# A change to a kernel

A Trainium2 kernel in Tile for eight cores. Each change is traced through the code before it is run; then its result is given, and at the end why.

## The inputs

From the reference program:

~~~python
kernel_name = 'mk_xattn_ffn_d1_seqx_r4_665f51'
~~~

The reference program's inputs, by name, type and shape, before any split over the cores:

~~~text
x: bfloat16 [16, 256, 256]
ctx_1024: bfloat16 [16, 256, 256]
L0_xattn_Wq: bfloat16 [256, 256]
L0_xattn_bq: bfloat16 [256]
L0_xattn_Wk: bfloat16 [256, 256]
L0_xattn_bk: bfloat16 [256]
L0_xattn_Wv: bfloat16 [256, 256]
L0_xattn_bv: bfloat16 [256]
L0_ffn_Wg: bfloat16 [256, 8]
L0_ffn_W1: bfloat16 [8, 256, 1024]
L0_ffn_b1: bfloat16 [8, 1024]
L0_ffn_W2: bfloat16 [8, 1024, 256]
L0_ffn_b2: bfloat16 [8, 256]
~~~

## The kernel

This version passes the check below.

~~~python
from contextlib import ExitStack
import concourse.bass as bass
import concourse.tile as tile
from concourse import mybir
from concourse.libnrt import get_dma_mask_from_physical, logical_to_physical_core_id, CoreAddress
from concourse.masks import make_identity
BF = mybir.dt.bfloat16
F32 = mybir.dt.float32
I32 = mybir.dt.int32
ALU = mybir.AluOpType
ACT = mybir.ActivationFunctionType
AX = mybir.AxisListType
NT = 4
D = 256
NE = 8
FF = 1024
NJ = 8
KSEL = 1024
IC = 3
FILL = 7
ITERS = 8
NC_ = 8
CAP = 96
MERGED = 5
EARLY = 3
BLOCKS = ((0, 2), (1, 3))
GROUPS = [list(range(8))]
def input_shard_spec():
    c = ("core_a", "core_b", "hbm")
    return {"x": (c, None, None), "ctx_1024": (c, None, None)}
def kernel(tc, ins, outs):
    nc = tc.nc
    x, ctx = ins["x"], ins["ctx_1024"]
    out = outs[0]
    with (
        tc.sbuf_pool(name="const", bufs=1) as cp,
        tc.sbuf_pool(name="work", bufs=2) as wp,
        tc.psum_pool(name="ps", bufs=1) as pp,
        ExitStack() as stack,
    ):
        xs = cp.tile([128, NT, D], BF, name="xs")
        cs = cp.tile([128, NT, D], BF, name="cs")
        wq = cp.tile([128, 2, D], BF, name="wq")
        wk = cp.tile([128, 2, D], BF, name="wk")
        wv = cp.tile([128, 2, D], BF, name="wv")
        bq = cp.tile([128, 2], BF, name="bq")
        bk = cp.tile([128, 2], BF, name="bk")
        bvb = cp.tile([128, D], BF, name="bvb")
        wg = cp.tile([128, 2, NE], BF, name="wg")
        b1 = cp.tile([128, NE, NJ], BF, name="b1")
        b2r = cp.tile([128, NE, D], BF, name="b2r")
        w1 = [cp.tile([128, 2, FF], BF, name=f"w1_{e}") for e in range(NE)]
        w2 = [cp.tile([128, NJ, D], BF, name=f"w2_{e}") for e in range(NE)]
        nc.scalar.preload_act_table_set("natural_log_exp_and_others")
        warm = cp.tile([128, 512], BF, name="warm")
        nc.vector.memset(warm[:], 0.0)
        eps = cp.tile([128, 1], F32, name="eps")
        nc.vector.memset(eps[:], 1e-5)
        nc.sync.dma_start(out=xs[:], in_=x.rearrange("b (s p) d -> p (b s) d", s=2))
        nc.scalar.dma_start(out=cs[:].rearrange("p (b s) d -> p b s d", s=2), in_=ctx.rearrange("b (p s) d -> p b s d", s=2))
        nc.sync.dma_start(out=wk[:], in_=ins["L0_xattn_Wk"].rearrange("(k p) e -> p k e", p=128))
        nc.scalar.dma_start(out=wq[:], in_=ins["L0_xattn_Wq"].rearrange("(k p) e -> p k e", p=128))
        nc.sync.dma_start(out=bk[:], in_=ins["L0_xattn_bk"].rearrange("(p m) -> p m", m=2))
        nc.scalar.dma_start(out=bq[:], in_=ins["L0_xattn_bq"].rearrange("(p m) -> p m", m=2))
        nc.sync.dma_start(out=wv[:], in_=ins["L0_xattn_Wv"].rearrange("(k p) e -> p k e", p=128))
        nc.sync.dma_start(out=wg[:], in_=ins["L0_ffn_Wg"].rearrange("(k p) e -> p k e", p=128))
        nc.sync.dma_start(out=bvb[:], in_=ins["L0_xattn_bv"][:].unsqueeze(0).broadcast_to((128, D)))
        nc.sync.dma_start(out=b1[:], in_=ins["L0_ffn_b1"].rearrange("e (p j) -> p e j", j=NJ))
        def load_expert(e, parts=2, after=None, which=(0, 1)):
            w1v = ins["L0_ffn_W1"][e].rearrange("(k p) f -> p k f", p=128)
            w2v = ins["L0_ffn_W2"][e].rearrange("(p j) d -> p j d", j=NJ)
            ds = []
            for w in which:
                dst, src = ((w1[e], w1v), (w2[e], w2v))[w]
                for i in range(parts):
                    c = slice(dst.shape[1] // parts * i, dst.shape[1] // parts * (i + 1))
                    ds.append(nc.sync.dma_start(out=dst[:, c], in_=src[:, c]))
            if after is not None:
                for d in ds:
                    follow(d, after)
        def follow(d, after):
            tc.add_manual_dep(d.ins, after.ins.name, mybir.DependencyInfo(mybir.DependencyClass.Sync, mybir.DependencyReason.DATA))
        for e in range(EARLY):
            load_expert(e, 1)
        load_expert(EARLY, 1, which=(0,))
        ident = cp.tile([128, 128], BF, name="ident")
        make_identity(nc, ident[:])
        ones_b = cp.tile([128, 128], BF, name="ones_b")
        nc.gpsimd.memset(ones_b[:], 1.0)
        upper = cp.tile([128, 128], BF, name="upper")
        nc.gpsimd.affine_select(out=upper[:], in_=ones_b[:], pattern=[[1, 128]], compare_op=ALU.is_gt,
                                fill=0.0, base=0, channel_multiplier=-1)
        iota1 = cp.tile([128, CAP], BF, name="iota1")
        nc.gpsimd.iota(iota1[:], pattern=[[1, CAP]], base=1, channel_multiplier=0, allow_small_or_imprecise_dtypes=True)
        slot = cp.tile([128, 1], F32, name="slot")
        nc.gpsimd.iota(slot[:], pattern=[[0, 1]], base=1, channel_multiplier=1, allow_small_or_imprecise_dtypes=True)
        pc = cp.tile([128, NE], I32, name="pc")
        nc.gpsimd.iota(pc[:], pattern=[[-1, NE]], base=0, channel_multiplier=1)
        steps = cp.tile([128, ITERS], F32, name="steps")
        for i in range(ITERS):
            nc.gpsimd.memset(steps[:, i:i + 1], 2.0 * float(NC_ + 1) ** -(i + 1))
        def pst(dt=F32, tag="mm", bufs=None):
            n = 512 if dt == F32 else 1024
            return pp.tile([128, n], dt, name=tag, tag=tag, bufs=bufs or {"mm": 3, "hid": 3, "tr": 1, "sm": 1}[tag])
        with tc.manual_schedule(engines={mybir.EngineType.PE, mybir.EngineType.Activation, mybir.EngineType.DVE}):
            wps = pst(tag="mm")
            for i in range(7):
                nc.tensor.matmul(wps[:], lhsT=warm[:, 0:128], rhs=warm[:], start=True, stop=True)
            def apply(src, dst, b, mv, r):
                for s in range(2):
                    nc.vector.tensor_scalar(dst[:, 2 * b + s, :], src[:, 2 * b + s, :], mv[:, s, 0:1], r[:, s:s + 1],
                                            op0=ALU.subtract, op1=ALU.mult)
            xn = cp.tile([128, NT, D], BF, name="xn")
            xnT = cp.tile([128, 2, 512], BF, name="xnT")
            ctxT = cp.tile([128, 2, 512], BF, name="ctxT")
            KT = cp.tile([128, 2, 512], BF, name="KT")
            QT = cp.tile([128, 2, 512], BF, name="QT")
            V = cp.tile([128, NT, D], BF, name="V")
            xb = cp.tile([128, NT, D], BF, name="xb")
            x1 = cp.tile([128, NT, D], F32, name="x1")
            y = cp.tile([128, NT, D], BF, name="y")
            yT = cp.tile([128, 2, 512], BF, name="yT")
            def tpair(src, b, tag):
                ps = pst(BF, tag)
                v = ps[:].rearrange("p (k c) -> p k c", k=2)
                for k in range(2):
                    for s in range(2):
                        nc.tensor.transpose(v[:, k, s * 128:s * 128 + 128], src[:, 2 * b + s, k * 128:(k + 1) * 128], ident[:])
                return v[:, :, 0:256]
            def stat2(src, b, engs="vv"):
                mv = wp.tile([128, 2, 2], F32, name="mv", bufs=4)
                sts = []
                for s in range(2):
                    st = wp.tile([128, 6], F32, name="st", bufs=4)
                    nc.vector.bn_stats(st[:], src[:, 2 * b + s, :])
                    sts.append(st)
                for s in range(2):
                    nc.vector.bn_aggr(mv[:, s, :], sts[s][:])
                return mv
            def fill(n, tag="sm"):
                ps = pst(tag=tag)
                for i in range(n):
                    nc.tensor.matmul(ps[:], lhsT=warm[:, 0:128], rhs=warm[:], start=True, stop=True)
            rem = cp.tile([128, NE], I32, name="rem")
            mask8 = cp.tile([128, NE], BF, name="mask8")
            cvec = cp.tile([128, 1], F32, name="cvec")
            nc.vector.tensor_scalar(rem[:], pc[:], 7, None, op0=ALU.bitwise_and)
            nc.vector.tensor_scalar(mask8[:], rem[:], 0, None, op0=ALU.is_equal)
            nc.vector.tensor_scalar(cvec[:], rem[:, 0:1], 1, None, op0=ALU.add)
            def proj(ps, w, src, b, m):
                for k in range(2):
                    nc.tensor.matmul(ps, lhsT=w[:, k, m::2], rhs=src[:, k, b * 256:(b + 1) * 256], start=(k == 0), stop=(k == 1))
            def evict_k(ps, b, m, act):
                dst = KT[:, m, b * 256:(b + 1) * 256]
                if act:
                    nc.scalar.activation(dst, ps, ACT.Identity, bias=bkf[:, m:m + 1])
                else:
                    nc.vector.tensor_scalar(dst, ps, bkf[:, m:m + 1], None, op0=ALU.add)
            def evict_q(ps, b, m, act):
                dst = QT[:, m, b * 256:(b + 1) * 256]
                if act:
                    nc.scalar.activation(dst, ps, ACT.Identity, bias=bqs[:, m:m + 1], scale=0.0625)
                else:
                    nc.vector.tensor_scalar(dst, ps, bqf[:, m:m + 1], 0.0625, op0=ALU.add, op1=ALU.mult)
            def rstd(r, var):
                nc.scalar.activation(r, var, ACT.Ln, bias=eps[:])
                nc.scalar.activation(r, r, ACT.Exp, scale=-0.5)
            rs = [wp.tile([128, 2], F32, name="rstd", bufs=4) for b in range(2)]
            P = [wp.tile([128, 2, 256], BF, name="P", bufs=2) for b in range(2)]
            PT = [wp.tile([128, 2, 256], BF, name="PT", bufs=2) for b in range(2)]
            sm = [wp.tile([128, 2], F32, name="sm", bufs=2) for b in range(2)]
            nm = [wp.tile([128, 2], F32, name="nm", bufs=2) for b in range(2)]
            rix = [wp.tile([128, 2], F32, name="ri", bufs=2) for b in range(2)]
            rng = cp.tile([128, 1], F32, name="rng")
            mv0 = []
            def normalize(b):
                if b == 0:
                    mv0.append(stat2(xs, 0))
                    rstd(rs[0][:], mv0[0][:, :, 1])
                    return
                mv = wp.tile([128, 2, 2], F32, name="mv", bufs=4)
                sts = [wp.tile([128, 6], F32, name="st", bufs=4) for s in range(2)]
                for s in range(2):
                    nc.vector.bn_stats(sts[s][:], xs[:, 2 + s, :])
                apply(xs, xn, 0, mv0[0], rs[0])
                for s in range(2):
                    nc.vector.bn_aggr(mv[:, s, :], sts[s][:])
                return mv
            def scores(b):
                v = pst(tag="hid")[:].rearrange("p (s c) -> p s c", s=2)
                for s in range(2):
                    t = 2 * b + s
                    for k in range(2):
                        nc.tensor.matmul(v[:, s, :], lhsT=QT[:, k, t * 128:(t + 1) * 128], rhs=KT[:, k, b * 256:(b + 1) * 256],
                                         start=(k == 0), stop=(k == 1))
                return v
            def values(b):
                ps = pst(tag="mm")
                for s in range(2):
                    t = 2 * b + s
                    for k in range(2):
                        nc.tensor.matmul(ps[:, s * D:(s + 1) * D], lhsT=ctxT[:, k, t * 128:(t + 1) * 128], rhs=wv[:, k, :],
                                         start=(k == 0), stop=(k == 1))
                return ps
            def exps(b, sc):
                for s in range(2):
                    nc.scalar.activation(P[b][:, s, :], sc[:, s, :], ACT.Exp, bias=nm[b][:, s:s + 1], accum_out=sm[b][:, s:s + 1])
            def p_transpose(b):
                pv = pst(BF, ("tr", "sm")[b])[:].rearrange("p (k c) -> p k c", k=2)
                for s in range(2):
                    for k in range(2):
                        nc.tensor.transpose(pv[:, k, s * 128:s * 128 + 128], P[b][:, s, k * 128:(k + 1) * 128], ident[:])
                nc.vector.tensor_copy(PT[b][:], pv[:, :, 0:256])
                nc.vector.reciprocal(rix[b][:], sm[b][:])
            def attend(b):
                a_ = pst(tag="mm")
                for s in range(2):
                    for k in range(2):
                        nc.tensor.matmul(a_[:, s * D:(s + 1) * D], lhsT=PT[b][:, k, s * 128:(s + 1) * 128], rhs=V[:, b * 2 + k, :],
                                         start=(k == 0), stop=(k == 1))
                return a_
            pool = tc.keep_in_program_order
            normalize(0)
            bkf = cp.tile([128, 2], F32, name="bkf")
            bqf = cp.tile([128, 2], F32, name="bqf")
            bqs = cp.tile([128, 2], F32, name="bqs")
            pool(nc.gpsimd.tensor_copy(bkf[:], bk[:]))
            pool(nc.gpsimd.tensor_copy(bqf[:], bq[:]))
            pool(nc.gpsimd.tensor_scalar(bqs[:], bqf[:], 0.0625, None, op0=ALU.mult))
            cps = [tpair(cs, 0, "tr"), tpair(cs, 1, "sm")]
            nc.scalar.copy(ctxT[:, :, 0:256], cps[0])
            mv = normalize(1)
            sq = cp.tile([128, 2, NE], BF, name="sq")
            pool(nc.gpsimd.tensor_tensor(sq[:], wg[:], wg[:], op=ALU.mult))
            wgr = cp.tile([128, 2, NE, NE], BF, name="wgr")
            pool(nc.gpsimd.tensor_copy(wgr[:], wg[:].unsqueeze(3).broadcast_to((128, 2, NE, NE))))
            for t in range(NT):
                pool(nc.gpsimd.tensor_tensor(xb[:, t, :], xs[:, t, :], bvb[:], op=ALU.add))
            nc.scalar.copy(ctxT[:, :, 256:512], cps[1])
            rstd(rs[1][:], mv[:, :, 1])
            xp = tpair(xn, 0, "hid")
            nc.vector.tensor_copy(xnT[:, :, 0:256], xp)
            kp = [pst(tag="mm") for m in range(2)]
            for m in range(2):
                proj(kp[m][:, 0:256], wk, ctxT, 0, m)
            qp = [pst(tag=("mm", "hid")[m]) for m in range(2)]
            for m in range(2):
                proj(qp[m][:, 0:256], wq, xnT, 0, m)
            for m in range(2):
                evict_k(kp[m][:, 0:256], 0, m, m == 0)
            apply(xs, xn, 1, mv, rs[1])
            for m in range(2):
                evict_q(qp[m][:, 0:256], 0, m, m == 0)
            kp = [pst(tag="mm") for m in range(2)]
            for m in range(2):
                proj(kp[m][:, 0:256], wk, ctxT, 1, m)
            xp = tpair(xn, 1, "hid")
            evict_k(kp[0][:, 0:256], 1, 0, True)
            evict_k(kp[1][:, 0:256], 1, 1, False)
            nc.scalar.copy(xnT[:, :, 256:512], xp)
            sc = [scores(0)]
            nc.vector.reduce_max(nm[0][:], sc[0], axis=AX.X, negate=True)
            qp = [pst(tag=("mm", "hid")[m]) for m in range(2)]
            for m in range(2):
                proj(qp[m][:, 0:256], wq, xnT, 1, m)
            for m in range(2):
                evict_q(qp[m][:, 0:256], 1, m, m == 0)
            exps(0, sc[0])
            rps = pst(tag="tr")
            for k in range(2):
                nc.tensor.matmul(rps[:, 0:NE], lhsT=ones_b[:], rhs=sq[:, k, :], start=(k == 0), stop=(k == 1))
            vps = [values(0)]
            nc.vector.reduce_max(rng[:], rps[:, 0:NE], axis=AX.X)
            sc.append(scores(1))
            nc.vector.tensor_scalar(rng[:], rng[:], 16.5 * 16.5, 1e-12, op0=ALU.mult, op1=ALU.add)
            nc.vector.reduce_max(nm[1][:], sc[1], axis=AX.X, negate=True)
            vps.append(values(1))
            nc.scalar.copy(V[:, 0:2, :].rearrange("p a d -> p (a d)"), vps[0][:])
            exps(1, sc[1])
            p_transpose(0)
            nc.scalar.copy(V[:, 2:4, :].rearrange("p a d -> p (a d)"), vps[1][:])
            nc.scalar.activation(rng[:], rng[:], ACT.Ln)
            nc.scalar.activation(rng[:], rng[:], ACT.Exp, scale=0.5)
            avp = [attend(0)]
            mvy = [wp.tile([128, 2, 2], F32, name="mvy", bufs=2) for b in range(2)]
            sums = [wp.tile([128, 1], F32, name="sums", bufs=2) for b in range(2)]
            nmean = [wp.tile([128, 1], F32, name="nmean", bufs=2) for b in range(2)]
            nmr = wp.tile([128, 1], F32, name="nmr", bufs=1)
            sts = [wp.tile([128, 6], F32, name="st", bufs=4) for b in range(2)]
            ry = [wp.tile([128, 2], F32, name="rstd", bufs=4) for b in range(2)]
            def make_x1(b, s):
                nc.vector.scalar_tensor_tensor(x1[:, 2 * b + s, :], avp[b][:, s * D:(s + 1) * D], rix[b][:, s:s + 1], xb[:, 2 * b + s, :],
                                               op0=ALU.mult, op1=ALU.add, **({"accum_out": sums[b][:]} if s else {}))
            def square(b):
                sqj = wp.tile([128, D], BF, name="sqj", bufs=2)
                nc.vector.tensor_scalar(nmean[b][:], sums[b][:], -0.0625 / D, None, op0=ALU.mult)
                nc.vector.tensor_scalar(mvy[b][:, 1, 0:1], sums[b][:], 1.0 / D, None, op0=ALU.mult)
                nc.scalar.activation(sqj[:], x1[:, 2 * b + 1, :], ACT.Square, bias=nmean[b][:], scale=0.0625, accum_out=mvy[b][:, 1, 1:2])
            def make_y(b, s):
                nc.vector.tensor_scalar(y[:, 2 * b + s, :], x1[:, 2 * b + s, :], mvy[b][:, s, 0:1], ry[b][:, s:s + 1],
                                        op0=ALU.subtract, op1=ALU.mult)
            make_x1(0, 1)
            p_transpose(1)
            avp.append(attend(1))
            fill(FILL, "mm")
            square(0)
            make_x1(0, 0)
            nc.vector.bn_stats(sts[0][:], x1[:, 0, :])
            make_x1(1, 1)
            nc.vector.bn_aggr(mvy[0][:, 0, :], sts[0][:])
            square(1)
            make_x1(1, 0)
            rstd(ry[0][:], mvy[0][:, :, 1])
            nc.vector.bn_stats(sts[1][:], x1[:, 2, :])
            make_y(0, 0)
            nc.vector.bn_aggr(mvy[1][:, 0, :], sts[1][:])
            make_y(0, 1)
            rstd(ry[1][:], mvy[1][:, :, 1])
            nc.vector.scalar_tensor_tensor(nmr[:], mvy[1][:, 1, 0:1], -1.0, ry[1][:, 1:2], op0=ALU.mult, op1=ALU.mult)
            make_y(1, 0)
            nc.scalar.activation(y[:, 3, :], x1[:, 3, :], ACT.Identity, bias=nmr[:], scale=ry[1][:, 1:2])
            tc.keep_in_program_order(nc.scalar.preload_act_table_set("gelu_and_others"))
            csteps = cp.tile([128, ITERS], F32, name="csteps")
            los = cp.tile([128, ITERS + 1], F32, name="los")
            cand0 = cp.tile([128, 1], F32, name="cand0")
            lps = [pst(tag="hid") for b in range(2)]
            lt_ps = pst(tag="hid")
            lt = lt_ps[:, 0:NT * NE].rearrange("p (t e) -> p t e", e=NE)
            lmine = cp.tile([NE * NE, 512], F32, name="lmine")
            ltok = cp.tile([128, NT, NE], F32, name="ltok")
            nc.gpsimd.tensor_scalar(steps[:], steps[:], rng[:], None, op0=ALU.mult)
            nc.gpsimd.tensor_scalar(csteps[:], steps[:], cvec[:], None, op0=ALU.mult)
            nc.gpsimd.tensor_scalar(los[:, 0:1], rng[:], -1.0, None, op0=ALU.mult)
            nc.gpsimd.tensor_tensor(cand0[:], csteps[:, 0:1], los[:, 0:1], op=ALU.add)
            tv = [tpair(y, 0, "tr")]
            nc.vector.tensor_copy(yT[:, :, 0:256], tv[0])
            fill(1, "mm")
            tv.append(tpair(y, 1, "sm"))
            nc.vector.tensor_copy(yT[:, :, 256:512], tv[1])
            for b in range(2):
                for k in range(2):
                    nc.tensor.matmul(lps[b][0:NE * NE, 0:256], lhsT=wgr[:, k].rearrange("p e c -> p (e c)"),
                                     rhs=yT[:, k, b * 256:(b + 1) * 256], start=(k == 0), stop=(k == 1))
                (nc.vector.tensor_copy, nc.scalar.copy)[b](lmine[:, b * 256:(b + 1) * 256], lps[b][0:NE * NE, 0:256])
            for t in range(NT):
                for k in range(2):
                    nc.tensor.matmul(lt[:, t, :], lhsT=yT[:, k, t * 128:(t + 1) * 128], rhs=wg[:, k, :], start=(k == 0), stop=(k == 1))
            nc.vector.tensor_copy(ltok[:], lt)
            lexp = cp.tile([128, 256], F32, name="lexp")
            ysh = cp.tile([128, NT, D], BF, name="ysh")
            lsh = cp.tile([128, NT, NE], F32, name="lsh")
            with tc.collective(replica_groups=GROUPS, shared_outs=[lexp[:], ysh[:], lsh[:]], sems=3) as cc:
                s0, s1, s2 = cc.sems
                i0 = cc.remote_dma_broadcast_einops(lexp[:], lmine[:], remote_sem=s0, rearrange="R (S c) (j f) -> S (R j c) f",
                                                    sizes={"j": 2, "c": 8})
                i2 = cc.remote_dma_broadcast_einops(lsh[:], ltok[:], remote_sem=s2, rearrange="R (S j) t e -> S (R j) t e")
                i1 = cc.remote_dma_broadcast_einops(ysh[:], y[:], remote_sem=s1, rearrange="R (S j) t d -> S (R j) t d")
                cc.wait_inc(s0, i0, acquire=[lexp[:]])
                cc.wait_inc(s2, i2, acquire=[lsh[:]])
                cc.wait_inc(s1, i1, acquire=[ysh[:]])
            cand = [cand0]
            cur = {}
            def search_j(i):
                junk = wp.tile([128, 256], BF, name="junk")
                cnt = wp.tile([128, 1], BF, name="cnt")
                first = nc.vector.tensor_scalar(junk[:], lexp[:], cand[0][:], None, op0=ALU.is_ge, op1=ALU.add, accum_out=cnt[:])
                if i + 1 < ITERS:
                    base = wp.tile([128, 1], F32, name="base")
                    nc.vector.tensor_tensor(base[:], los[:, i:i + 1], csteps[:, i + 1:i + 2], op=ALU.add)
                    cur["base"] = base
                cur["cnt"] = cnt
                return first
            def search_t(i):
                tot = pst(tag="sm")
                nc.tensor.matmul(tot[:, 0:NE], lhsT=cur["cnt"][:].broadcast_to((128, 128)), rhs=mask8[:], start=True, stop=True)
                cur["tot"] = tot
            def search_a(i):
                first = search_j(i)
                search_t(i)
                return first
            def search_b(i):
                ge = wp.tile([128, NE], F32, name="ge")
                kk = wp.tile([128, 1], F32, name="kk")
                nc.vector.tensor_scalar(ge[:], cur["tot"][:, 0:NE], KSEL - 0.5, None, op0=ALU.is_ge, op1=ALU.add, accum_out=kk[:])
                if i + 1 < ITERS:
                    c = wp.tile([128, 1], F32, name="cand")
                    nc.vector.scalar_tensor_tensor(c[:], kk[:], steps[:, i:i + 1], cur["base"][:], op0=ALU.mult, op1=ALU.add)
                    cand[0] = c
                nc.vector.scalar_tensor_tensor(los[:, i + 1:i + 2], kk[:], steps[:, i:i + 1], los[:, i:i + 1], op0=ALU.mult, op1=ALU.add)
            def share(i, name):
                thr = cp.tile([128, NE, 1], F32, name=name)
                with tc.collective(replica_groups=GROUPS, shared_outs=[thr[:]], sems=1) as cc:
                    (s,) = cc.sems
                    n = cc.remote_dma_broadcast_einops(thr[:], los[:, i:i + 1], remote_sem=s, repeat="R p f -> S p R f")
                    cc.wait_inc(s, n, acquire=[thr[:]])
                return thr
            def gates(l, thr, name, dt):
                m = cp.tile([128, NT, NE], dt, name=name)
                i = nc.vector.tensor_tensor(m[:], l[:], thr[:].rearrange("p e o -> p (e o)").unsqueeze(1).broadcast_to((128, NT, NE)), op=ALU.is_ge)
                return m, i
            hid0 = cp.tile([128, NJ, 512], BF, name="hid0")
            o0 = cp.tile([128, NT, D], BF, name="o0")
            def dense():
                for j in range(NJ):
                    ps = pst(tag="hid")
                    for k in range(2):
                        nc.tensor.matmul(ps[:], lhsT=w1[0][:, k, j::NJ], rhs=yT[:, k, :], start=(k == 0), stop=(k == 1))
                        if k == 1:
                            nc.scalar.activation(hid0[:, j, :], ps[:], ACT.Gelu, bias=b1[:, 0, j:j + 1])
                        yield 2
                for h in range(2):
                    o = pst()
                    for s in range(2):
                        t = 2 * h + s
                        for j in range(NJ):
                            nc.tensor.matmul(o[:, s * D:(s + 1) * D], lhsT=hid0[:, j, t * 128:(t + 1) * 128], rhs=w2[0][:, j, :],
                                             start=(j == 0), stop=(j == NJ - 1))
                            if s == 1 and j == NJ - 1:
                                nc.scalar.copy(o0[:, 2 * h:2 * h + 2, :].rearrange("p s d -> p (s d)"), o[:])
                            yield 1
            dgen = dense()
            def adv(n):
                while n > 0:
                    c = next(dgen, None)
                    if c is None:
                        return
                    n -= c
            adv(11)
            gate = search_a(0)
            load_expert(3, 2, gate, (1,))
            load_expert(4, 2, gate, (0,))
            adv(9)
            search_b(0)
            search_a(1)
            adv(9)
            search_b(1)
            search_a(2)
            adv(9)
            search_b(2)
            thr_c = share(IC, "thr_c")
            search_a(3)
            adv(9)
            search_b(3)
            search_a(4)
            adv(2)
            mc, gate = gates(lsh, thr_c, "mc", BF)
            load_expert(4, 2, gate, (1,))
            follow(nc.sync.dma_start(out=b2r[:].rearrange("p e d -> p (e d)"),
                                     in_=ins["L0_ffn_b2"].rearrange("e d -> (e d)").unsqueeze(0).broadcast_to((128, NE * D))), gate)
            load_expert(5, 2, gate, (0,))
            pos = pst(tag="tr")
            pv = pos[:, 0:NT * NE].rearrange("p (t e) -> p t e", e=NE)
            nc.tensor.matmul(pos[:, 0:NT * NE], lhsT=upper[:], rhs=mc[:].rearrange("p t e -> p (t e)"), start=True, stop=False)
            nc.tensor.matmul(pos[:, 2 * NE:4 * NE], lhsT=ones_b[:], rhs=mc[:, 0:2, :].rearrange("p t e -> p (t e)"), start=False, stop=True)
            psel = cp.tile([128, NT, NE], F32, name="psel")
            nc.vector.scalar_tensor_tensor(psel[:], pv, 1.0, mc[:], op0=ALU.add, op1=ALU.mult)
            pselb = cp.tile([128, NT * NE], BF, name="pselb")
            pselT = cp.tile([NT * NE, 128], BF, name="pselT")
            pos_d = nc.dram_tensor("pos_d", [NT * NE, 128], BF).ap()
            posr = cp.tile([CAP, NT, NE, 128], BF, name="posr")
            G = cp.tile([128, NT, NE], F32, name="G")
            G0 = cp.tile([128, NT], F32, name="G0")
            Gm = cp.tile([128, NT, NE], F32, name="Gm")
            Gmb = cp.tile([128, NT, NE], BF, name="Gmb")
            GmT = cp.tile([NT * NE, 128], BF, name="GmT")
            gate_d = nc.dram_tensor("gate_d", [NT * NE, 128], BF).ap()
            gater = cp.tile([CAP, NT, NE, 128], BF, name="gater")
            o0b = cp.tile([128, NT, D], F32, name="o0b")
            x1s = cp.tile([128, NT, D], BF, name="x1s")
            x1b = cp.tile([128, NT, D], BF, name="x1b")
            g0 = cp.tile([128, NT], F32, name="g0")
            over = cp.tile([128, 1], F32, name="over")
            overi = cp.tile([128, 1], I32, name="overi")
            res = cp.tile([128, 2, 2, D], BF, name="res")
            obuf = [[nc.dram_tensor(f"obuf{i}{h}", [1024, D], BF).ap() for h in range(2)] for i in range(2)]
            obuf_own = [nc.dram_tensor(f"obuf_own{i}", [256, D], BF).ap() for i in range(2)]
            units = [((0, 1), e) for e in range(1, MERGED + 1)] + [((bi,), e) for bi in range(2) for e in range(MERGED + 1, NE)]
            n = len(units)
            keys = [(bi, e) for bi in range(2) for e in range(1, NE)]
            sel, ys, hid, os_, sT = ({} for _ in range(5))
            made = set()
            acc = [None, None]
            coll = []
            def replicate(src, mid, dram, dst):
                ps = pst(BF, "tr")
                nc.tensor.transpose(ps[0:NT * NE, 0:128], src, ident[:])
                nc.vector.tensor_copy(mid[:], ps[0:NT * NE, 0:128])
                nc.sync.dma_start(out=dram[:, :], in_=mid[:])
                return lambda: nc.sync.dma_start(out=dst[:].rearrange("p t e c -> p (t e c)"),
                                                 in_=dram.rearrange("a c -> (a c)").unsqueeze(0).broadcast_to((CAP, NT * NE * 128)))
            def make_sT(key):
                bi, e = key
                sT[key] = wp.tile([CAP, 2, 128], BF, name="sT", bufs=len(keys))
                tc.keep_in_program_order(nc.gpsimd.tensor_scalar(sT[key][:], posr[:, bi::2, e, :], slot[0:CAP, :], None, op0=ALU.is_equal))
            def make_gated_sT(key):
                bi, e = key
                sT[key] = wp.tile([CAP, 2, 128], BF, name="sT", bufs=len(keys))
                nc.vector.scalar_tensor_tensor(sT[key][:], posr[:, bi::2, e, :], slot[0:CAP, :], gater[:, bi::2, e, :],
                                               op0=ALU.is_equal, op1=ALU.mult)
            def gate_sT(key):
                bi, e = key
                tc.keep_in_program_order(nc.gpsimd.tensor_tensor(sT[key][:], sT[key][:], gater[:, bi::2, e, :], op=ALU.mult))
            def make_sel(u):
                if u < n and units[u] not in made:
                    made.add(units[u])
                    bs, e = units[u]
                    for bi in bs:
                        s = sel[bi, e] = wp.tile([128, 2, CAP], BF, name="sel", bufs=8)
                        for i, t in enumerate(BLOCKS[bi]):
                            nc.vector.tensor_scalar(s[:, i, :], iota1[:], psel[:, t, e:e + 1], None, op0=ALU.is_equal)
            def gather_mm(u):
                bs, e = units[u]
                w = len(bs) * CAP
                g = pst()
                for k in range(2):
                    for q, bi in enumerate(bs):
                        for i, t in enumerate(BLOCKS[bi]):
                            nc.tensor.matmul(g[:, k * w + q * CAP:k * w + (q + 1) * CAP], lhsT=ysh[:, t, k * 128:(k + 1) * 128],
                                             rhs=sel[bi, e][:, i, :], start=(i == 0), stop=(i == 1))
                return g
            def gather_cp(u, g):
                w = len(units[u][0]) * CAP
                ys[u] = wp.tile([128, 2, w], BF, name=f"ys{w}", bufs=3)
                nc.vector.tensor_copy(ys[u][:].rearrange("p k c -> p (k c)"), g[:, 0:2 * w])
            def gather(u):
                if u < n:
                    make_sel(u)
                    gather_cp(u, gather_mm(u))
            def ffn1(u, half):
                if u >= n:
                    return
                bs, e = units[u]
                nb = len(bs)
                w = nb * CAP
                if u not in hid:
                    hid[u] = wp.tile([128, NJ, 2 * CAP], BF, name="hids", bufs=3)
                for q in range(half * nb, half * nb + nb):
                    ps = pst(tag="hid")
                    js = range(4 // nb * q, 4 // nb * (q + 1))
                    for i, j in enumerate(js):
                        for k in range(2):
                            nc.tensor.matmul(ps[:, i * w:(i + 1) * w], lhsT=w1[e][:, k, j::NJ], rhs=ys[u][:, k, :],
                                             start=(k == 0), stop=(k == 1))
                    for i, j in enumerate(js):
                        nc.scalar.activation(hid[u][:, j, 0:w], ps[:, i * w:(i + 1) * w], ACT.Gelu, bias=b1[:, e, j:j + 1])
            def ffn2(u, halves=1):
                if u >= n:
                    return
                bs, e = units[u]
                w = D // halves
                for q, bi in enumerate(bs):
                    os_[bi, e] = []
                    for h in range(halves):
                        o = pst()
                        for j in range(NJ):
                            nc.tensor.matmul(o[0:CAP, 0:w], lhsT=hid[u][:, j, q * CAP:(q + 1) * CAP],
                                             rhs=w2[e][:, j, h * w:(h + 1) * w], start=(j == 0), stop=(j == NJ - 1))
                        t = wp.tile([CAP, w], BF, name=f"os{w}", bufs=14 if halves == 1 else 2)
                        nc.vector.tensor_tensor(t[:], o[0:CAP, 0:w], b2r[0:CAP, e, h * w:(h + 1) * w], op=ALU.add)
                        os_[bi, e].append(t)
            def final_gates():
                thr = thr_f
                m, gate = gates(lsh, thr, "mf", F32)
                nc.vector.tensor_tensor(Gm[:], m[:], G[:], op=ALU.mult)
                nc.vector.tensor_copy(Gmb[:], Gm[:])
                nc.vector.scalar_tensor_tensor(g0[:], ltok[:, :, 0], thr[:, 0, :], G0[:], op0=ALU.is_ge, op1=ALU.mult)
                return gate
            def make_x1b(t):
                nc.vector.scalar_tensor_tensor(x1b[:, t, :], o0b[:, t, :], g0[:, t:t + 1], x1[:, t, :], op0=ALU.mult, op1=ALU.add)
            def send_x1():
                with tc.collective(replica_groups=GROUPS, shared_outs=[x1s[:]], sems=1) as cc:
                    (s,) = cc.sems
                    k = cc.remote_dma_broadcast_einops(x1s[:], x1b[:], remote_sem=s, rearrange="R (S j) t d -> S (R j) t d")
                    cc.wait_inc(s, k, acquire=[x1s[:]])
            def count_overflow():
                ps = pst(tag="sm")
                for i in range(2):
                    nc.tensor.matmul(ps[:, 0:2 * NE], lhsT=ones_b[:], rhs=mc[:, 2 * i:2 * i + 2, :].rearrange("p t e -> p (t e)"),
                                     start=(i == 0), stop=(i == 1))
                nc.vector.tensor_reduce(over[:], ps[:, 0:2 * NE].rearrange("p (t e) -> p t e", e=NE)[:, :, 1:NE], axis=AX.XY, op=ALU.max)
                nc.vector.tensor_scalar(overi[:], over[:], CAP + 0.5, None, op0=ALU.is_gt)
            flag = [None]
            def load_flag():
                flag[0] = nc.values_load(overi[0:1, 0:1], min_val=0, max_val=1,
                                         skip_runtime_bounds_check_because="is_gt gives 0 or 1, and it is only compared")
            def overflow():
                with tc.If(flag[0] > 0, preferred_fallthrough_block=True):
                    go = cp.tile([128, NT, NE], F32, name="go")
                    nc.vector.scalar_tensor_tensor(go[:], psel[:], CAP + 0.5, Gm[:], op0=ALU.is_gt, op1=ALU.mult)
                    ov = cp.tile([128, NT, D], F32, name="ov")
                    nc.vector.tensor_copy(ov[:], x1s[:])
                    yoT = cp.tile([128, 2, 512], BF, name="yoT")
                    for t in range(NT):
                        ps = pst(BF, "mm")
                        for k in range(2):
                            nc.tensor.transpose(ps[:, k * 128:(k + 1) * 128], ysh[:, t, k * 128:(k + 1) * 128], ident[:])
                        nc.vector.tensor_copy(yoT[:, :, t * 128:(t + 1) * 128], ps[:, 0:256].rearrange("p (k c) -> p k c", k=2))
                    w1o = cp.tile([128, 2, FF], BF, name="w1o")
                    w2o = cp.tile([128, NJ, D], BF, name="w2o")
                    b1o = cp.tile([128, NJ], BF, name="b1o")
                    b2o = cp.tile([128, D], BF, name="b2o")
                    tmp = cp.tile([128, D], F32, name="tmp")
                    goc = cp.tile([128, NT], F32, name="goc")
                    with tc.For_i(1, NE, name="experts") as e:
                        one = bass.ds(e, 1)
                        nc.sync.dma_start(out=w1o[:], in_=ins["L0_ffn_W1"][one].rearrange("e (k p) f -> p (e k) f", p=128))
                        nc.sync.dma_start(out=w2o[:], in_=ins["L0_ffn_W2"][one].rearrange("e (p j) d -> p (e j) d", j=NJ))
                        nc.sync.dma_start(out=b1o[:], in_=ins["L0_ffn_b1"][one].rearrange("e (p j) -> p (e j)", j=NJ))
                        nc.sync.dma_start(out=b2o[:], in_=ins["L0_ffn_b2"][one].broadcast_to((128, D)))
                        nc.vector.tensor_copy(goc[:].unsqueeze(2), go[:, :, one])
                        for j in range(NJ):
                            ps = pst(tag="hid")
                            for k in range(2):
                                nc.tensor.matmul(ps[:], lhsT=w1o[:, k, j::NJ], rhs=yoT[:, k, :], start=(k == 0), stop=(k == 1))
                            nc.scalar.activation(hid0[:, j, :], ps[:], ACT.Gelu, bias=b1o[:, j:j + 1])
                        for t in range(NT):
                            o = pst()
                            for j in range(NJ):
                                nc.tensor.matmul(o[:, 0:D], lhsT=hid0[:, j, t * 128:(t + 1) * 128], rhs=w2o[:, j, :],
                                                 start=(j == 0), stop=(j == NJ - 1))
                            nc.vector.tensor_tensor(tmp[:], o[:, 0:D], b2o[:], op=ALU.add)
                            nc.vector.scalar_tensor_tensor(ov[:, t, :], tmp[:], goc[:, t:t + 1], ov[:, t, :],
                                                           op0=ALU.mult, op1=ALU.add)
                    nc.vector.tensor_copy(x1s[:], ov[:])
            def combine(key):
                bi, e = key
                if acc[bi] is None:
                    acc[bi] = [pst(tag="sm"), pst(tag="tr")]
                    if bi == 1:
                        for i, t in enumerate(BLOCKS[bi]):
                            nc.tensor.matmul(acc[bi][i][:, 0:D], lhsT=ident[:], rhs=x1s[:, t, :], start=True, stop=False,
                                             skip_group_check=True)
                w = D // len(os_[key])
                for h, r in enumerate(os_[key]):
                    for i in range(2):
                        nc.tensor.matmul(acc[bi][i][:, h * w:(h + 1) * w], lhsT=sT[key][:, i, :], rhs=r[:],
                                         start=(key == (0, 1)), stop=(e == NE - 1), skip_group_check=True)
                if e == NE - 1:
                    finish(bi)
            def finish(bi):
                for i, t in enumerate(BLOCKS[bi]):
                    if bi == 0:
                        nc.vector.tensor_tensor(res[:, bi, i, :], acc[bi][i][:, 0:D], x1s[:, t, :], op=ALU.add)
                    else:
                        (nc.vector.tensor_copy, nc.scalar.copy)[i](res[:, bi, i, :], acc[bi][i][:, 0:D])
                if bi == 0:
                    coll.append(stack.enter_context(tc.collective(replica_groups=GROUPS, shared_outs=[o[:] for b in obuf + [obuf_own] for o in b], sems=6)))
                cc = coll[0]
                for arm in tc.SwitchCoreId([mybir.EngineType.Pool, mybir.EngineType.SP], n=256):
                    rank = arm.logical % 8
                    lg0 = arm.logical - rank
                    phys = [logical_to_physical_core_id(lg0 + r, arm.node_id_4, trn_type="TRN2") for r in range(8)]
                    masks = [get_dma_mask_from_physical(p, phys[0]) for p in phys]
                    to = CoreAddress.from_physical(phys[0])
                    rows = out.rearrange("(r b) (s p) d -> s b r p d", b=2, s=2)[bi]
                    if rank == 0:
                        own = obuf_own[bi]
                        cc.remote_dma(own.rearrange("(b r j) d -> r j b d", b=2, j=16), res[:, bi], remote_sem=cc.sems[4 + bi], pid=to.pnc,
                                      routing_id=to.rid, dma_engine_mask=masks[0])
                        for i in range(2):
                            ob = obuf[bi][i]
                            cc.wait_inc(cc.sems[2 * bi + i], sum(bin(m).count("1") for m in masks[1:]), acquire=[ob[:]])
                            nc.sync.dma_start(out=rows[i][:, 16:], in_=ob.rearrange("(r p) d -> r p d", p=128)[:, 16:])
                            if i == 0:
                                cc.wait_inc(cc.sems[4 + bi], bin(masks[0]).count("1"), acquire=[own[:]])
                                nc.sync.dma_start(out=rows[:, :, 0:16], in_=own.rearrange("(b r j) d -> b r j d", b=2, j=16))
                    else:
                        for i in range(2):
                            dst = obuf[bi][i].rearrange("(r s j) d -> s r j d", s=8, j=16)[rank]
                            cc.remote_dma(dst, res[:, bi, i], remote_sem=cc.sems[2 * bi + i], pid=to.pnc, routing_id=to.rid,
                                          dma_engine_mask=masks[rank])
            make_sel(0)
            adv(5)
            gm = gather_mm(0)
            search_b(4)
            search_j(5)
            gather_cp(0, gm)
            adv(4)
            search_t(5)
            nc.vector.tensor_copy(pselb[:], psel[:].rearrange("p t e -> p (t e)"))
            search_b(5)
            adv(100)
            search_j(6)
            make_sel(1)
            ffn1(0, 0)
            search_t(6)
            gm = gather_mm(1)
            search_b(6)
            search_j(7)
            gather_cp(1, gm)
            replicate(pselb[:], pselT, pos_d, posr)()
            load_expert(5, 2, None, (1,))
            ffn1(0, 1)
            search_t(7)
            search_b(7)
            thr_f = share(ITERS, "thr_f")
            for t in range(NT):
                nc.gpsimd.tensor_tensor(o0b[:, t, :], o0[:, t, :], b2r[:, 0, :], op=ALU.add)
            make_sel(2)
            ffn1(1, 0)
            nc.scalar.activation(G[:], lsh[:], ACT.Tanh, scale=0.5)
            nc.scalar.activation(G0[:], ltok[:, :, 0], ACT.Tanh, scale=0.5)
            gather(2)
            nc.vector.tensor_scalar(G[:], G[:], 0.5, 0.5, op0=ALU.mult, op1=ALU.add)
            nc.vector.tensor_scalar(G0[:], G0[:], 0.5, 0.5, op0=ALU.mult, op1=ALU.add)
            ffn1(1, 1)
            make_sel(3)
            gate = final_gates()
            ffn2(0)
            spread = replicate(Gmb[:].rearrange("p t e -> p (t e)"), GmT, gate_d, gater)
            load_expert(6, 2, gate)
            ffn1(2, 0)
            gather(3)
            spread()
            load_expert(7, 2, gate)
            for key in keys[0:7]:
                make_sT(key)
            for key in keys[0:7]:
                gate_sT(key)
            ffn1(2, 1)
            make_sel(4)
            ffn2(1)
            count_overflow()
            first_late = units.index(((1,), MERGED + 1))
            done = []
            def combines(u):
                ready = {(bi, e) for bs, e in units[:u - 1] for bi in bs}
                more = 4 if (0, NE - 1) not in done else 8
                while len(done) < len(keys) and more and keys[len(done)] in ready:
                    key = keys[len(done)]
                    combine(key)
                    done.append(key)
                    more = more - 1 if key != (0, NE - 1) else 0
            for u in range(3, n + 2):
                if u == 4:
                    load_flag()
                if u == 7:
                    overflow()
                if u == first_late + 1:
                    combines(u)
                ffn1(u, 0)
                gather(u + 1)
                make_sel(u + 2)
                if u < 5:
                    make_x1b(2 * u - 6)
                    make_x1b(2 * u - 5)
                if u == 4:
                    send_x1()
                for key in keys[2 * u - 3:min(2 * u - 1, 14)] if u >= 5 else ():
                    make_gated_sT(key)
                if u >= n:
                    ffn2(u - 1, halves=2)
                if u >= 5 and u != first_late + 1:
                    combines(u)
                if u == first_late:
                    ffn2(u - 1)
                ffn1(u, 1)
                if u < n and u != first_late:
                    ffn2(u - 1)
~~~

## The check

Each version is built for the chip and then run in the instruction-level simulator with its race detector on. The run must end, and the outputs must be finite and agree with the reference within bounds. A version can fail by a data race, a semaphore race, a deadlock, NaN or inf, wrong values, a read of memory that it has not written, or a refusal by the build. The simulator fills memory that was never written with NaN and refuses most reads of bytes that still belong to an earlier tile. Tile gives a tile its slot at its first write; tiles of one tag take their slots in the order in which the code first writes them, while other ready work may be reordered; a deadlock over slots is found when the kernel is built.

## Change 1, to the kernel above

~~~diff
--- before.py
+++ after.py
@@ -246,46 +246,46 @@
             qp = [pst(tag=("mm", "hid")[m]) for m in range(2)]
             for m in range(2):
                 proj(qp[m][:, 0:256], wq, xnT, 0, m)
+            apply(xs, xn, 1, mv, rs[1])
             for m in range(2):
                 evict_k(kp[m][:, 0:256], 0, m, m == 0)
-            apply(xs, xn, 1, mv, rs[1])
             for m in range(2):
                 evict_q(qp[m][:, 0:256], 0, m, m == 0)
+            xp = tpair(xn, 1, "hid")
+            nc.scalar.copy(xnT[:, :, 256:512], xp)
             kp = [pst(tag="mm") for m in range(2)]
             for m in range(2):
                 proj(kp[m][:, 0:256], wk, ctxT, 1, m)
-            xp = tpair(xn, 1, "hid")
             evict_k(kp[0][:, 0:256], 1, 0, True)
             evict_k(kp[1][:, 0:256], 1, 1, False)
-            nc.scalar.copy(xnT[:, :, 256:512], xp)
             sc = [scores(0)]
-            nc.vector.reduce_max(nm[0][:], sc[0], axis=AX.X, negate=True)
             qp = [pst(tag=("mm", "hid")[m]) for m in range(2)]
             for m in range(2):
                 proj(qp[m][:, 0:256], wq, xnT, 1, m)
             for m in range(2):
                 evict_q(qp[m][:, 0:256], 1, m, m == 0)
+            nc.vector.reduce_max(nm[0][:], sc[0], axis=AX.X, negate=True)
             exps(0, sc[0])
             rps = pst(tag="tr")
             for k in range(2):
                 nc.tensor.matmul(rps[:, 0:NE], lhsT=ones_b[:], rhs=sq[:, k, :], start=(k == 0), stop=(k == 1))
             vps = [values(0)]
+            sc.append(scores(1))
             nc.vector.reduce_max(rng[:], rps[:, 0:NE], axis=AX.X)
-            sc.append(scores(1))
-            nc.vector.tensor_scalar(rng[:], rng[:], 16.5 * 16.5, 1e-12, op0=ALU.mult, op1=ALU.add)
             nc.vector.reduce_max(nm[1][:], sc[1], axis=AX.X, negate=True)
+            exps(1, sc[1])
             vps.append(values(1))
-            nc.scalar.copy(V[:, 0:2, :].rearrange("p a d -> p (a d)"), vps[0][:])
-            exps(1, sc[1])
+            nc.vector.tensor_copy(V[:, 0:2, :].rearrange("p a d -> p (a d)"), vps[0][:])
+            fill(1)
             p_transpose(0)
             nc.scalar.copy(V[:, 2:4, :].rearrange("p a d -> p (a d)"), vps[1][:])
-            nc.scalar.activation(rng[:], rng[:], ACT.Ln)
-            nc.scalar.activation(rng[:], rng[:], ACT.Exp, scale=0.5)
             avp = [attend(0)]
+            p_transpose(1)
+            avp.append(attend(1))
+            fill(FILL, "mm")
             mvy = [wp.tile([128, 2, 2], F32, name="mvy", bufs=2) for b in range(2)]
             sums = [wp.tile([128, 1], F32, name="sums", bufs=2) for b in range(2)]
             nmean = [wp.tile([128, 1], F32, name="nmean", bufs=2) for b in range(2)]
-            nmr = wp.tile([128, 1], F32, name="nmr", bufs=1)
             sts = [wp.tile([128, 6], F32, name="st", bufs=4) for b in range(2)]
             ry = [wp.tile([128, 2], F32, name="rstd", bufs=4) for b in range(2)]
             def make_x1(b, s):
@@ -300,25 +300,23 @@
                 nc.vector.tensor_scalar(y[:, 2 * b + s, :], x1[:, 2 * b + s, :], mvy[b][:, s, 0:1], ry[b][:, s:s + 1],
                                         op0=ALU.subtract, op1=ALU.mult)
             make_x1(0, 1)
-            p_transpose(1)
-            avp.append(attend(1))
-            fill(FILL, "mm")
+            nc.vector.tensor_scalar(rng[:], rng[:], 16.5 * 16.5, 1e-12, op0=ALU.mult, op1=ALU.add)
+            make_x1(0, 0)
             square(0)
-            make_x1(0, 0)
+            nc.scalar.activation(rng[:], rng[:], ACT.Ln)
+            nc.scalar.activation(rng[:], rng[:], ACT.Exp, scale=0.5)
+            make_x1(1, 1)
             nc.vector.bn_stats(sts[0][:], x1[:, 0, :])
-            make_x1(1, 1)
-            nc.vector.bn_aggr(mvy[0][:, 0, :], sts[0][:])
             square(1)
             make_x1(1, 0)
+            nc.vector.bn_aggr(mvy[0][:, 0, :], sts[0][:])
             rstd(ry[0][:], mvy[0][:, :, 1])
             nc.vector.bn_stats(sts[1][:], x1[:, 2, :])
-            make_y(0, 0)
             nc.vector.bn_aggr(mvy[1][:, 0, :], sts[1][:])
-            make_y(0, 1)
             rstd(ry[1][:], mvy[1][:, :, 1])
-            nc.vector.scalar_tensor_tensor(nmr[:], mvy[1][:, 1, 0:1], -1.0, ry[1][:, 1:2], op0=ALU.mult, op1=ALU.mult)
-            make_y(1, 0)
-            nc.scalar.activation(y[:, 3, :], x1[:, 3, :], ACT.Identity, bias=nmr[:], scale=ry[1][:, 1:2])
+            for b in range(2):
+                for s in range(2):
+                    make_y(b, s)
             tc.keep_in_program_order(nc.scalar.preload_act_table_set("gelu_and_others"))
             csteps = cp.tile([128, ITERS], F32, name="csteps")
             los = cp.tile([128, ITERS + 1], F32, name="los")
@@ -334,7 +332,7 @@
             nc.gpsimd.tensor_tensor(cand0[:], csteps[:, 0:1], los[:, 0:1], op=ALU.add)
             tv = [tpair(y, 0, "tr")]
             nc.vector.tensor_copy(yT[:, :, 0:256], tv[0])
-            fill(1, "mm")
+            fill(2, "mm")
             tv.append(tpair(y, 1, "sm"))
             nc.vector.tensor_copy(yT[:, :, 256:512], tv[1])
             for b in range(2):
@@ -689,7 +687,6 @@
             search_j(7)
             gather_cp(1, gm)
             replicate(pselb[:], pselT, pos_d, posr)()
-            load_expert(5, 2, None, (1,))
             ffn1(0, 1)
             search_t(7)
             search_b(7)
@@ -701,7 +698,8 @@
             nc.scalar.activation(G[:], lsh[:], ACT.Tanh, scale=0.5)
             nc.scalar.activation(G0[:], ltok[:, :, 0], ACT.Tanh, scale=0.5)
             gather(2)
-            nc.vector.tensor_scalar(G[:], G[:], 0.5, 0.5, op0=ALU.mult, op1=ALU.add)
+            gate = nc.vector.tensor_scalar(G[:], G[:], 0.5, 0.5, op0=ALU.mult, op1=ALU.add)
+            load_expert(5, 2, gate, (1,))
             nc.vector.tensor_scalar(G0[:], G0[:], 0.5, 0.5, op0=ALU.mult, op1=ALU.add)
             ffn1(1, 1)
             make_sel(3)
~~~

### Trace

1. The hunks in the order of the diff:
 - Front section: `apply(xs, xn, 1, ...)` moves before the first K evictions. `xp = tpair(xn, 1, "hid")` and its ACT copy into `xnT[:, :, 256:512]` move before the second K projection. `reduce_max(nm[0])` moves after the second Q eviction.
 - `scores(1)` precedes `reduce_max(rng)`, and `exps(1)` precedes `values(1)`. V[0:2] is evicted by DVE instead of ACT. A new `fill(1)` uses PSUM tag "sm". The Ln/Exp on `rng` move later.
 - `p_transpose(1)`, `attend(1)` and `fill(FILL, "mm")` move before `make_x1(0, 1)`. `nmr` is removed.
 - The order of `rng` scaling, `square`, `bn_*` and `make_y` changes. y[:, 3] is now made by DVE.
 - `fill(1, "mm")` becomes `fill(2, "mm")`.
 - The w2[5] load moves after the DVE op on `G` and gains a Sync dependency on it.

2. Tag "hid" has 3 slots. First writes in program order are: h1 = xp for block 0, h2 = qp[1] for block 0, h3 = xp for block 1, h4 = sc[0], h5 = qp[1] for block 1, h6 = sc[1], then h7 to h9 = lps and lt. Does any first write need a release that is later in the manual order? h4 needs h1, read by `tensor_copy(xnT[:, :, 0:256], xp)`, earlier. h5 needs h2, read by `evict_q(qp[1]..., 0, 1, False)`, earlier. h6 needs h3, read by the ACT copy into xnT, now earlier still. h7 needs h4, read by the moved `reduce_max` and `exps(0)`. h8 and h9 need the second Q eviction and `exps(1)`. All are earlier, so the "hid" ring closes.

3. Tag "mm" has 3 slots. After the warm-up tile (PE only), number from m1: kp for block 0 = m1, m2; qp[0] = m3; kp for block 1 = m4, m5; qp[0] for block 1 = m6; vps[0] = m7; vps[1] = m8; avp[0] = m9; avp[1] = m10; fill 7 = m11; fill 2 = m12. m4 and m5 need `evict_k(..., 0, m, ...)`, which still precedes them. m6 needs the ACT `evict_q` of m3. m7 and m8 need `evict_k(kp[0]..., 1, 0, True)` and `evict_k(kp[1]..., 1, 1, False)`. m9 needs the eviction of m6.

4. m10 is the tightest. avp[0] is still unread when `attend(1)` writes, because every `make_x1` is now later. Does PE then wait on something behind it? m10 takes the slot of m7, whose only reader is `nc.vector.tensor_copy(V[:, 0:2, :]...)`, before `p_transpose(0)`. m11 takes the slot of m8, read by `nc.scalar.copy(V[:, 2:4, :]...)`, before `attend(0)`. m9 and m10 may stay live while m11 has the third slot. m12 needs one free slot: m11 has no reader, and m9 is read by `make_x1(0, 1)` and `make_x1(0, 0)`, both before the fill of 2. There is no cycle.

5. Tags "tr" and "sm" have one slot each. "tr": cps[0] (ACT copy), rps (`reduce_max(rng[:], rps...)`), the P transpose of block 0 (copy to PT[0]), tv[0]. Each read precedes the next first write. "sm": cps[1] (ACT copy), new `fill(1)`, the P transpose of block 1, tv[1]. The fill has no reader, so its tile is released after its PE matmul, and the transpose follows on PE. The Trainium skill's TensorE page states that matmuls start and complete in program order, and both use all 128 rows, so no row-tile conflict arises. The fill reads `warm`, set by `nc.vector.memset(warm[:], 0.0)`.

6. Front data flow. `apply(xs, xn, 1, mv, rs[1])` needs `mv` from `normalize(1)` and rs[1] from `rstd(rs[1][:], mv[:, :, 1])`. Both are written above. The PE transposes of xn tiles 2 and 3 come after that apply. ACT order is evict_k 0, evict_q 0, copy xnT, then evict_k of block 1. The copy waits for the transposes, which wait for DVE's apply and earlier work only. The second `proj(..., wq, xnT, 1, m)` is after the copy. `bkf`, `bqf` and `bqs` are written by the earlier Pool operations.

7. Attention data flow. `exps(0)` needs nm[0], whose `reduce_max` now stands immediately before it. It was moved behind the DVE Q eviction, whose PE producers need h5 and m6 only, so it blocks nothing. `exps(1)` follows `reduce_max(nm[1])`. `attend(0)` reads PT[0] and V[0:2], with both writers on DVE above it; `attend(1)` reads PT[1] and V[2:4]. Is the new V copy legal? VectorE may read PSUM and write bf16 in SBUF, with one PSUM input and 512 elements on each side. The result has the same dtype as the ACT copy gave.

8. Could two engines meet in a bank? vps[0] has PE writes and then the DVE read; vps[1] has its own bank and an ACT read. DVE and ACT reads of sc[b] are on one tile, separated by the nm dependency. The accumulation groups in `values` and `attend` remain sequential within each bank: k=0 starts and k=1 ends before s=1 starts. The PSUM rule about interleaved groups is therefore not touched.

9. `rng`: `reduce_max(rng)` writes; then the scale by 16.5*16.5 sits after `make_x1(0, 1)`; then Ln and Exp on ACT; then Pool's `steps` and `los` operations read it. No reader falls between the old and new places. Ln and Exp still come before `preload_act_table_set("gelu_and_others")`, so the required table set is active. Square sits before and after them, also before the preload as previously.

10. Layer norm: `make_x1(0, 1)` writes sums[0] before `square(0)`, and `make_x1(1, 1)` writes sums[1] before `square(1)`. `bn_stats(sts[0])` follows `make_x1(0, 0)`, and `bn_aggr(mvy[0][:, 0, :])` precedes `rstd(ry[0]...)`; the s=1 half comes from `square(0)`. For b=1, `bn_stats(sts[1])` follows `make_x1(1, 0)` and the aggregate precedes its rstd. rix[1] is written by `p_transpose(1)`. First-write orders of sums, mvy, sts and ry are 0 then 1. Tag "st" has 4 buffers: the two new tiles reuse slots read in stat2. No ring stalls.

11. Is a use of `nmr` left? Its tile, its writer and the one Identity activation all disappear. y[:, 3] is made by `make_y(1, 1)` as (x1 - mean) * ry, the same formula as tiles 0 to 2. The old form was x1*r - mean*r; only rounding differs. A bf16 bit may change and shift a token near a threshold, which is the only numeric exposure. All four y tiles are written before `tpair(y, ...)` and before the ysh send.

12. Expert load: `gate = nc.vector.tensor_scalar(G...)` supplies `.ins` as the gate from `search_j` did. `load_expert(5, 2, gate, (1,))` makes two w2[5] DMAs wait for it. Does that DVE op wait for the load? It needs the ACT Tanh of `lsh`, which arrived with the earlier collective and was read already by `gates(lsh, thr_c, ...)`. The first reader of w2[5] is `ffn2` of unit 4, inside the late loop, well after. The later `gate = final_gates()` overwrites the name before the loads of experts 6 and 7, so they use the intended one. The SP queue gains a wait on a DVE op with no dependence on a later SP item.

13. The fill of 2 writes m12 twice with start=True, as larger fills do. SBUF falls by the 4 bytes of `nmr` before padding, so space does not tighten. No semaphore or collective is added.

14. Every moved read keeps its writer above it, and each slot reuse waits only for earlier work. The riskiest new access is `attend(1)` writing an "mm" slot while avp[0] is unread; the DVE copy of vps[0] into V[:, 0:2] frees its slot first. The remaining risk is small rounding in y[:, 3] near a routing threshold. The forecast is that the version passes.

Verdict before the run: it passes the check (chance of passing: 94 in 100).

### Result

The version passed the check.

## Why change 1 passed

A near version deadlocked:

~~~text
concourse.bass_interp.DeadlockException: Deadlock detected!
Tile tr_339 (needed by I-340, InstMatmult from kernel.py::212) is waiting for a slot of tag 'tr' (without tag= or offset=, a tile's tag is its name) of pool 'ps' (bufs=1); all of that tag's slots are held by tr_315.
If the tiles on a line above must be live at the same time, raise bufs= for their tag or give some of them another tag.
Core 0, ins I-341, InstMatmult from kernel.py::212 deadlocked waiting for instruction I-340, InstMatmult from kernel.py::212 to start in instruction I-341
[cut]
~~~

From that version to this one:

~~~diff
--- before.py
+++ after.py
@@ -272,4 +272,5 @@
             vps = [values(0)]
             sc.append(scores(1))
+            nc.vector.reduce_max(rng[:], rps[:, 0:NE], axis=AX.X)
             nc.vector.reduce_max(nm[1][:], sc[1], axis=AX.X, negate=True)
             exps(1, sc[1])
@@ -279,5 +280,4 @@
             p_transpose(0)
             nc.scalar.copy(V[:, 2:4, :].rearrange("p a d -> p (a d)"), vps[1][:])
-            nc.vector.reduce_max(rng[:], rps[:, 0:NE], axis=AX.X)
             avp = [attend(0)]
             p_transpose(1)
~~~

The tightest place is PSUM tag "tr", which has one slot (`"tr": 1` in `pst`). `rps` takes it, and the next tile of that tag is the one `p_transpose(0)` writes, since `("tr", "sm")[b]` picks "tr" for block 0. The only reader of `rps` is `nc.vector.reduce_max(rng[:], rps[:, 0:NE], axis=AX.X)`. In this version it stands after `sc.append(scores(1))`, ahead of `p_transpose(0)` and its DVE copy `nc.vector.tensor_copy(PT[b][:], pv[:, :, 0:256])`.

The near version had that read after `p_transpose(0)`. DVE and PE are in `tc.manual_schedule`, so DVE kept the copy ahead of the read. The transposes wait for the slot, the slot waits for the read, the read stands behind the copy, and the copy waits for the transposes. The message shows this: `tr_339`, needed by I-340, waits on tag 'tr' (bufs=1) held by `tr_315`. Counted back from the first hunk header of change 1, line 212 is the `nc.tensor.transpose` call in `p_transpose`, which takes tag "tr" only for block 0. So `tr_339` is that transpose tile, and `tr_315` is `rps`, the "tr" tile just before it. The two differing places move only the read of `rps`.

The deciding rule comes from the code (one slot, fixed order) and the message: in a one-slot tag, the last read of a tile must stand before any same-engine instruction that depends on the next tile. A deadlock found at build gives no program, so it says nothing of the chip.

The trace in hindsight. The forecast was right. Step 5 decided it: it listed the "tr" tiles as cps[0], `rps`, the block 0 transpose and tv[0], and found that "Each read precedes the next first write". Recounted, the "hid" chain of nine tiles, the "mm" chain up to m12 and the two w2[5] DMAs hold.



Step 14 named the "mm" slot of `attend(1)` as riskiest; the near run shows that the "tr" slot was the closer one, which step 5 had closed. The pass settles, for the simulator's inputs, the doubt of steps 11 and 14 on rounding of y[:, 3] near a threshold. No step rested on left-out lines.

To carry over. When reads are reordered in a manually scheduled section, check for each one-slot PSUM tag that the old tile's last read comes before the reading engine's first instruction that depends on the tag's next tile.
